# A change to a kernel

A Trainium2 kernel in Tile for eight cores. Each change is traced through the code before it is run; then its result is given, and at the end why.

## The inputs

From the reference program:

~~~python
kernel_name = 'mk_adj_resnorm_d4_adj_r2_d38b7b'
~~~

The reference program's inputs, by name, type and shape, before any split over the cores:

~~~text
x: bfloat16 [4096, 128]
adj: bfloat16 [4096, 4096]
L0_gnn_W1: bfloat16 [128, 128]
L0_gnn_b1: bfloat16 [128]
L0_gnn_W2: bfloat16 [128, 128]
L0_gnn_b2: bfloat16 [128]
L1_gnn_Wq: bfloat16 [128, 128]
L1_gnn_bq: bfloat16 [128]
L1_gnn_Wk: bfloat16 [128, 128]
L1_gnn_bk: bfloat16 [128]
L1_gnn_Wv: bfloat16 [128, 128]
L1_gnn_bv: bfloat16 [128]
L1_gnn_Ws: bfloat16 [128, 128]
L1_gnn_bs: bfloat16 [128]
L1_gnn_Wb: bfloat16 [384, 1]
L2_gnn_W: bfloat16 [128, 128]
L2_gnn_b: bfloat16 [128]
L3_gnn_d_list: bfloat16 [3, 4096]
L3_gnn_weight: bfloat16 [128, 128]
L3_gnn_filt: bfloat16 [3, 4096]
L3_gnn_bias: bfloat16 [128]
~~~

## The kernel

This version passes the check below. Parts that the changes do not touch are left out, as marked.

~~~python
from contextlib import ExitStack
from concourse import mybir
import concourse.bass as bass
from concourse.masks import make_identity
AF = mybir.ActivationFunctionType
OP = mybir.AluOpType
bf = mybir.dt.bfloat16
f32 = mybir.dt.float32
f16 = mybir.dt.float16
u32 = mybir.dt.uint32
i32 = mybir.dt.int32
AX = mybir.AxisListType
ALL = ("core_a", "core_b", "hbm")
GRP = [list(range(8))]
NS = 96
# ... lines 16 to 22 left out
def kernel(tc, ins, outs):
# ... lines 24 to 26 left out
    V, S, G, T = nc.vector, nc.scalar, nc.gpsimd, nc.tensor
    out = outs[0]
    def bcast(ap1, p=128):
        return ap1.unsqueeze(0).to_broadcast([p, ap1.shape[0]])
    def U(r, it):
        return (it // 2) * 16 + r * 2 + it % 2
    with ExitStack() as es0:
        P = es0.enter_context(tc.sbuf_pool(name="per", bufs=1))
        W = es0.enter_context(tc.sbuf_pool(name="wk", bufs=2))
        PA = es0.enter_context(tc.psum_pool(name="pa", bufs=2))
        PB = es0.enter_context(tc.psum_pool(name="pb", bufs=4))
        def big(dt=f32):
# ... lines 39 to 44 stand in the diff
                        for k, (d, s) in enumerate(pairs)]
                for k, (d, s) in enumerate(pairs):
                    cc.wait_inc(cc.sems[k], incs[k], acquire=[d])
        E = es0.enter_context(tc.sbuf_pool(name="early", bufs=1))
        an = [E.tile([128, 4096], bf, name=f"an{t}", tag=f"an{t}") for t in range(4)]
        av = [a[:].rearrange("p (r c f) -> p r f c", r=8, f=4) for a in an]
        Ar = A[:, :].rearrange("(p t) j -> t p j", t=4)
        pid = nc.scalar.partition_id()
        xl = P.tile([128, 4, 128], bf, name="xl")
        nc.scalar.dma_start(out=xl[:], in_=x[bass.ds(pid * 512, 512), :].rearrange("(p t) d -> p t d", t=4))
        for t in range(4):
            for g in range(2):
                nc.sync.dma_start(out=an[t][:, g * 2048:(g + 1) * 2048], in_=Ar[t, :, g * 2048:(g + 1) * 2048])
        def loadw(name):
# ... lines 59 to 75 stand in the diff
        make_identity(nc, idf[:])
        idb = P.tile([128, 128], bf, name="idb")
        V.tensor_copy(idb[:], idf[:])
        idh = P.tile([128, 128], f16, name="idh")
        V.tensor_copy(idh[:], idf[:])
        onef = P.tile([128, 128], f32, name="onef")
# ... lines 82 to 90 stand in the diff
        iob = P.tile([128, 128], bf, name="iob")
# ... lines 92 to 130 stand in the diff
        for it in range(4):
# ... lines 132 to 137 stand in the diff
                for hf in range(2):
                    for n in range(16):
                        T.matmul(ps[hf][:, 0:256], lhsT=ys[c][:, n // 2, (n % 2) * 128:(n % 2) * 128 + 128],
# ... lines 141 to 149 stand in the diff
        V.tensor_copy(b1f[:], cb[:])
        zl = P.tile([128, 512], f16, name="zl", tag="h1")
        z2 = P.tile([128, 512], f32, name="z2", tag="gC")
        zd = P.tile([128, 512], f16, name="zd", tag="h2")
        sql = P.tile([64, 512], f16, name="sql", tag="h3")
        def zpost(hf, ps):
            sl = slice(hf * 256, (hf + 1) * 256)
            u1 = W.tile([128, 256], f16, name="u1", tag="t5")
            S.copy(u1[:], ps)
            pz = sm()
            T.matmul(pz[:, 0:256], lhsT=W1[:], rhs=u1[:], start=True, stop=True)
            zt = W.tile([128, 256], f32, name="zt", tag="t1")
# ... lines 162 to 196 stand in the diff
                    for h in range(2):
                        o = pt[:, h * 512:(h + 1) * 512]
# ... lines 199 to 278 stand in the diff
        kt = P.tile([128, 512], bf, name="kt", tag="h4")
# ... lines 280 to 285 stand in the diff
            u2 = W.tile([128, 256], bf, name="u2", tag="t5")
            S.copy(u2[:], ps)
            po = sm()
            pre = W.tile([128, 2, 128], f32, name="pre")
            for k in range(2):
# ... lines 291 to 297 stand in the diff
            S.copy(x1t[:, sl], pt[:, 0:256])
            pk = sm()
            T.matmul(pk[:, 0:256], lhsT=Wk[:], rhs=x1t[:, sl], start=True, stop=True)
            V.tensor_scalar(kt[:, sl], pk[:, 0:256], b1f[:, 1:2], None, OP.add)
# ... lines 302 to 409 stand in the diff
        kna = P.tile([128, 8, 4], f32, name="kna")
        exchange([(kna[:], nrm[:, 1, :])])
        V.tensor_reduce(nrm[:, 1, :], kna[:].rearrange("p r h -> p h r"), axis=AX.X, op=OP.max)
        pn = sm()
        for k in range(2):
            T.transpose(pn[0:4, k * 128:(k + 1) * 128], nrm[:, k, :], idf[:])
        m2 = P.tile([4, 2], f32, name="m2")
        V.tensor_reduce(m2[:], pn[0:4, 0:256].rearrange("p (k c) -> p k c", k=2), axis=AX.X, op=OP.max)
        V.tensor_mul(m2[:, 0:1], m2[:, 0:1], m2[:, 1:2])
        T.transpose(pn[0:1, 256:260], m2[:, 0:1], idf[0:4, 0:4])
        bd = P.tile([1, 4], f32, name="bd")
        V.tensor_scalar(bd[:], pn[0:1, 256:260], QK_BOUND * QK_BOUND, None, OP.is_le)
        bm = P.tile([1, 2], f32, name="bm")
        V.tensor_reduce(bm[:, 0:1], bd[:], axis=AX.X, op=OP.min)
# ... lines 424 to 480 stand in the diff
            V.tensor_add(tot[:], acc[hf][:, 0:264].rearrange("p (a c) -> p a c", a=8),
                         pvd[:, hf * 2:hf * 2 + 2, :, :].rearrange("p a h c -> p (a h) c"))
            dn = W.tile([128, 8], f32, name="dn")
            V.tensor_scalar(dn[:], tot[:, :, 32], 0.0, None, OP.is_equal)
            V.tensor_add(dn[:], dn[:], tot[:, :, 32])
            V.reciprocal(dn[:], dn[:])
            for k in range(2):
                V.tensor_mul(ob[:, hf * 2 + k, :].rearrange("p (c h) -> p h c", h=4), tot[:, k * 4:k * 4 + 4, 0:32],
# ... lines 489 to 493 left out
        x2 = P.tile([128, 4, 128], f32, name="x2", tag="gB")
        x2b = P.tile([128, 4, 128], bf, name="x2b", tag="h1")
        x3 = P.tile([128, 4, 128], f32, name="x3", tag="gC")
        x3b = P.tile([128, 4, 128], bf, name="x3b", tag="h4")
        n1 = P.tile([128, 4, 128], bf, name="n1", tag="h2")
        vs = P.tile([128, 4, 128], bf, name="vs", tag="h3")
        x4 = P.tile([128, 4, 128], bf, name="x4", tag="h0")
        blx = P.tile([128, 4], f32, name="blx")
        for it in range(4):
            tm = W.tile([128, 128], f32, name="tmg")
            V.tensor_tensor_reduce(tm[:], xr[:, it, :], wbx[:], 1.0, 0.0, OP.mult, OP.add, blx[:, it:it + 1])
        for hf in range(2):
            tl = slice(hf * 2, hf * 2 + 2)
            blo = W.tile([128, 2], f32, name="blo")
            for k in range(2):
                tm = W.tile([128, 128], f32, name="tmg")
                V.tensor_tensor_reduce(tm[:], ob[:, hf * 2 + k, :], wbo[:], 1.0, 0.0, OP.mult, OP.add, blo[:, k:k + 1])
# ... lines 511 to 516 stand in the diff
            V.tensor_sub(df[:], xr[:, tl, :], ob[:, tl, :])
            sm1 = W.tile([128, 2, 128], f32, name="sm1", tag="t2")
            V.tensor_add(sm1[:], ob[:, tl, :], x1[:, tl, :])
# ... lines 520 to 560 stand in the diff
        amul(xchg(x3b), l3a)
        V.tensor_add(x3[:], x3[:], rb[:, 4:5, :].to_broadcast([128, 4, 128]))
        def l3b(hf, ps):
            tl = slice(hf * 2, hf * 2 + 2)
            uu = W.tile([128, 256], f32, name="uuf", tag="t3")
            S.copy(uu[:], ps)
            po = sm()
            for k in range(2):
# ... lines 569 to 575 stand in the diff
        for c in range(2):
            nc.sync.dma_start(out=ov_[:, :, c * 256:(c + 1) * 256], in_=fin[c][:])
~~~

## The check

Each version is built for the chip and then run in the instruction-level simulator with its race detector on. The run must end, and the outputs must be finite and agree with the reference within bounds. A version can fail by a data race, a semaphore race, a deadlock, NaN or inf, wrong values, a read of memory that it has not written, or a refusal by the build. The simulator fills memory that was never written with NaN and refuses most reads of bytes that still belong to an earlier tile. Tile gives a tile its slot at its first write; tiles of one tag take their slots in the order in which the code first writes them, while other ready work may be reordered; a deadlock over slots is found when the kernel is built. The race detector takes semaphore waits and drains, with what follows from them, as order. Queue order serves between TensorE's matmuls and transposes, except in the row-tile case below; on another engine it does not order a compute instruction's write after an earlier compute instruction's read, whatever the distance. It also counts as data races, when nothing orders them, two engines on one PSUM bank and 32-partition quadrant, reads included; two matmuls from different row tiles of one tiling mode into one bank and quadrant; and two Pool instructions in which different Q7 cores both read or both write the same 16 partitions, the cores being counted from each operand's start partition. A wait on an engine's compute instruction covers its earlier compute instructions. Most reads of SBUF or PSUM bytes last written under another tensor's name are refused, padding included.

## Change 1, to the kernel above

~~~diff
--- before.py
+++ after.py
@@ -39,6 +39,8 @@
             return PA.tile([128, 1024 if dt == f32 else 2048], dt, name="bigps", tag="big")
         def sm(dt=f32):
             return PB.tile([128, 512 if dt == f32 else 1024], dt, name="smps", tag="sm")
+        def rpow(dst, src, mat):
+            G.tensor_tensor(out=dst, in0=src, in1=mat, op=OP.pow)
         def exchange(pairs):
             with tc.collective(replica_groups=GRP, shared_outs=[d for d, _ in pairs], sems=len(pairs)) as cc:
                 incs = [cc.remote_dma_broadcast_einops(d, s, remote_sem=cc.sems[k], repeat="R p f -> S p R f")
@@ -59,17 +61,18 @@
             w = P.tile([128, 128], bf, name=name)
             nc.sync.dma_start(out=w[:], in_=ins[name][:, :])
             return w
+        K = es0.enter_context(tc.sbuf_pool(name="topk", bufs=1))
         W1, W2, Wq, Wk, Wv, Ws, WL2, WL3 = [loadw(n) for n in (
             "L0_gnn_W1", "L0_gnn_W2", "L1_gnn_Wq", "L1_gnn_Wk", "L1_gnn_Wv", "L1_gnn_Ws", "L2_gnn_W", "L3_gnn_weight")]
         cb = P.tile([128, 2], bf, name="cb")
         for k, n in enumerate(("L0_gnn_b1", "L1_gnn_bk")):
             nc.sync.dma_start(out=cb[:, k:k + 1], in_=ins[n][:].unsqueeze(1))
-        rb = P.tile([128, 7, 128], bf, name="rb")
+        rb = P.tile([128, 8, 128], bf, name="rb")
         for k, n in enumerate(("L0_gnn_b2", "L1_gnn_bv", "L1_gnn_bs", "L2_gnn_b", "L3_gnn_bias", "L1_gnn_bq", "L1_gnn_bk")):
             nc.sync.dma_start(out=rb[:, k, :], in_=bcast(ins[n][:]))
         wb = P.tile([128, 3, 128], bf, name="wb")
         nc.sync.dma_start(out=wb[:].rearrange("p a b -> p (a b)"), in_=bcast(ins["L1_gnn_Wb"][:, :].rearrange("a b -> (a b)")))
-        dl = P.tile([3, 2, 512], bf, name="dl")
+        dl = P.tile([3, 2, 512], bf, name="dl", tag="xg")
         nc.sync.dma_start(out=dl[:, 0, :], in_=ins["L3_gnn_d_list"][:, :])
         nc.sync.dma_start(out=dl[:, 1, :], in_=ins["L3_gnn_filt"][:, :])
         idf = P.tile([128, 128], f32, name="idf")
@@ -82,9 +85,13 @@
         V.memset(onef[:], 1.0)
         oneb = P.tile([128, 128], bf, name="oneb")
         V.memset(oneb[:], 1.0)
-        eps = P.tile([128, 1], f32, name="eps")
-        V.memset(eps[:], 1e-5)
-        io = P.tile([128, 128], f32, name="io")
+        mhalf = P.tile([128, 4], f32, name="mhalf")
+        V.memset(mhalf[:], -0.5)
+        phalf = P.tile([128, 4], f32, name="phalf")
+        V.memset(phalf[:], 0.5)
+        warm = P.tile([128, 1], f32, name="warm")
+        S.activation(warm[:], onef[:, 0:1], AF.Exp)
+        io = P.tile([128, 128], f32, name="io", tag="oq")
         G.iota(io[:], pattern=[[1, 128]], base=0, channel_multiplier=0, allow_small_or_imprecise_dtypes=True)
         ioc = P.tile([128, 1], f32, name="ioc")
         G.iota(ioc[:], pattern=[[0, 1]], base=0, channel_multiplier=1, allow_small_or_imprecise_dtypes=True)
@@ -92,39 +99,60 @@
         V.tensor_copy(iob[:], io[:])
         upb = P.tile([128, 128], bf, name="upb")
         V.tensor_scalar(upb[:], io[:], ioc[:, 0:1], None, OP.is_gt)
+        iorep = K.tile([128, NS, 32], bf, name="iorep", tag="ts1")
+        V.tensor_copy(iorep[:], iob[:, 0:NS].unsqueeze(2).to_broadcast([128, NS, 32]))
         sqw = P.tile([128, 128], f16, name="sqw")
         V.memset(sqw[:], 0.0)
         V.memset(sqw[0:1, :], -16.0)
         V.memset(sqw[32:33, :], -16.0)
         vt = P.tile([128, 4, 4, 33], bf, name="vt")
         G.memset(vt[:, :, :, 32:33], 1.0)
+        pidv = nc.vector.partition_id()
         at = P.tile([128, 32, 512], bf, name="at")
         rs = P.tile([128, 4], f32, name="rs")
         d1 = P.tile([128, 4], f32, name="d1")
-        lnd = P.tile([128, 4], f32, name="lnd")
         yl = P.tile([128, 4, 128], f16, name="yl", tag="h0")
-        y1 = [W.tile([128, 8, 256], f16, name=f"ex{c}", tag=f"ex{c}") for c in range(2)]
-        for it in range(4):
+        y1 = [W.tile([128, 8, 128], f16, name=f"y1{t}", tag=f"y{t}", bufs=1) for t in range(4)]
+        cns = P.tile([128, 4, 32], f32, name="cns", tag="oh")
+        for it in range(4):
+            isl = slice(it * 128, (it + 1) * 128)
             for g in range(2):
                 pt = big(bf)
                 for b in range(16):
                     ch, r, k = b // 8, g * 4 + (b % 8) // 2, b % 2
                     T.transpose(pt[:, b * 128:(b + 1) * 128], av[it][:, r, 2 * ch + k, :], idb[:])
                 for ch in range(2):
-                    o = at[:, ch * 16 + g * 8:ch * 16 + g * 8 + 8, it * 128:(it + 1) * 128]
+                    o = at[:, ch * 16 + g * 8:ch * 16 + g * 8 + 8, isl]
                     i_ = pt[:, ch * 1024:(ch + 1) * 1024].rearrange("p (k c) -> p k c", k=8)
                     if ch == 0:
                         V.tensor_copy(o, i_)
                     else:
                         S.copy(o, i_)
             pr = sm()
-            for u in range(32):
-                T.matmul(pr[:, 0:1], lhsT=at[:, u, it * 128:(it + 1) * 128], rhs=oneb[:, 0:1], start=u == 0, stop=u == 31)
+            for n in range(32):
+                u = (n // 8 % 2) * 16 + n // 16 * 8 + n % 8
+                T.matmul(pr[:, 0:1], lhsT=at[:, u, isl], rhs=oneb[:, 0:1], start=n == 0, stop=n == 31)
             V.tensor_copy(rs[:, it:it + 1], pr[:, 0:1])
-            S.activation(lnd[:, it:it + 1], rs[:, it:it + 1], AF.Ln)
-            S.activation(d1[:, it:it + 1], lnd[:, it:it + 1], AF.Exp, scale=-0.5)
-            V.tensor_scalar_mul(yl[:, it, :], xl[:, it, :], d1[:, it:it + 1])
-        exchange([(y1[c][:], yl[:, 2 * c:2 * c + 2, :].rearrange("p k d -> p (k d)")) for c in range(2)])
+            rpow(d1[:, it:it + 1], rs[:, it:it + 1], mhalf[:, 0:1])
+            S.mul(yl[:, it, :], xl[:, it, :], d1[:, it:it + 1])
+            exchange([(y1[it][:], yl[:, it, :])])
+        for it in range(4):
+            isl = slice(it * 128, (it + 1) * 128)
+            for g in range(2):
+                mt = K.tile([128, 16, 128], bf, name=f"mt{it}{g}", tag=f"za{g}")
+                V.tensor_scalar(mt[:], at[:, g * 16:(g + 1) * 16, isl], 0.0, None, OP.not_equal)
+                pc = sm()
+                for k in range(16):
+                    T.matmul(pc[:, k:k + 1], lhsT=mt[:, k, :], rhs=oneb[:, 0:1], start=True, stop=True)
+                V.tensor_copy(cns[:, it, g * 16:(g + 1) * 16], pc[:, 0:16])
+        dsc = P.tile([3, 512], f32, name="dsc", tag="oht")
+        V.tensor_mul(dsc[:], dl[:, 0, :], dl[:, 0, :])
+        V.tensor_mul(dsc[:], dsc[:], dl[:, 1, :])
+        psc = sm()
+        for it in range(4):
+            T.matmul(psc[:, it:it + 1], lhsT=dsc[:].rearrange("j (p t) -> j t p", t=4)[:, it, :], rhs=onef[0:3, 0:1], start=True, stop=True)
+        scl = P.tile([128, 4], f32, name="scl")
+        V.tensor_copy(scl[:], psc[:, 0:4])
         pd = sm()
         dg = P.tile([128, 4, 128], f32, name="dg", tag="gA")
         dbc = P.tile([128, 512], f32, name="dbc", tag="gB")
@@ -132,6 +160,17 @@
             V.tensor_scalar_mul(dg[:, it, :], idf[:], d1[:, it:it + 1])
             T.matmul(pd[:, it * 128:(it + 1) * 128], lhsT=onef[:], rhs=dg[:, it, :], start=True, stop=True)
         S.copy(dbc[:], pd[:])
+        def amul4(ys, extra, post):
+            ps = [sm(), sm()]
+            for t in range(4):
+                for hf in range(2):
+                    for r in range(8):
+                        T.matmul(ps[hf][:, 0:256], lhsT=ys[t][:, r, 0:128], rhs=at[:, U(r, t), hf * 256:(hf + 1) * 256],
+                                 start=t == 0 and r == 0, stop=t == 3 and r == 7 and extra is None)
+                    if t == 3:
+                        if extra is not None:
+                            extra(hf, ps[hf])
+                        post(hf, ps[hf][:, 0:256])
         def amul(ys, post):
             ps = [sm(), sm()]
             for c in range(2):
@@ -141,9 +180,37 @@
                                  rhs=at[:, c * 16 + n, hf * 256:(hf + 1) * 256], start=c == 0 and n == 0, stop=c == 1 and n == 15)
                     if c == 1:
                         post(hf, ps[hf][:, 0:256])
-        K = es0.enter_context(tc.sbuf_pool(name="topk", bufs=1))
+        dv = P.tile([128, 4], f32, name="dv")
+        dnz = P.tile([128, 4], f32, name="dnz")
+        for it in range(4):
+            blk = an[it][:, bass.ds(pidv * 512, 512)].rearrange("p (c f) -> p f c", f=4)[:, it, :]
+            dm = W.tile([128, 128], bf, name="dm", tag="t5")
+            V.tensor_tensor_reduce(dm[:], blk, idb[:], 1.0, 0.0, OP.mult, OP.add, dv[:, it:it + 1])
+            V.tensor_sub(blk, blk, dm[:])
+        V.tensor_scalar(dnz[:], dv[:], 0.0, None, OP.not_equal)
+        for it in range(4):
+            col = cns[:, it, bass.ds(pidv * 2 + U(0, it), 1)]
+            V.tensor_sub(col, col, dnz[:, it:it + 1])
+        fl = P.tile([128, 128], bf, name="fl")
+        V.tensor_scalar(fl[:], cns[:].rearrange("p a b -> p (a b)"), 1.0, None, OP.min)
+        pp = sm()
+        T.matmul(pp[:, 0:128], lhsT=upb[:], rhs=fl[:], start=True, stop=False)
+        for it in range(1, 4):
+            for i2 in range(it):
+                T.matmul(pp[:, it * 32:(it + 1) * 32], lhsT=oneb[:], rhs=fl[:, i2 * 32:(i2 + 1) * 32], start=False, stop=it == 3 and i2 == 2)
+        ptot = sm()
+        for it in range(4):
+            T.matmul(ptot[:, 0:32], lhsT=oneb[:], rhs=fl[:, it * 32:(it + 1) * 32], start=it == 0, stop=it == 3)
+        pos1 = P.tile([128, 128], f32, name="pos1", tag="oq")
+        V.scalar_tensor_tensor(pos1[:], pp[:, 0:128], 1.0, fl[:], OP.add, OP.mult)
+        posm = P.tile([128, 128], bf, name="posm")
+        V.tensor_scalar(posm[:], pos1[:], 256.0, -1.0, OP.min, OP.add)
+        totm = P.tile([128, 1], f32, name="totm")
+        V.tensor_reduce(totm[:], ptot[:, 0:32], axis=AX.X, op=OP.max)
+        sel = [P.tile([128, NS, 32], bf, name=f"sel{it}") for it in range(4)]
+        def mksel(it):
+            V.tensor_tensor(sel[it][:], iorep[:], posm[:, it * 32:(it + 1) * 32].unsqueeze(1).to_broadcast([128, NS, 32]), OP.is_equal)
         sqa = [K.tile([128, 8, 256], f16, name=f"sqa{c}", tag=f"sqa{c}") for c in range(2)]
-        za = [K.tile([128, 8, 256], f16, name=f"za{c}", tag=f"za{c}") for c in range(2)]
         for c in range(2):
             G.memset(sqa[c][64:128, :, :], 0.0)
         b1f = P.tile([128, 2], f32, name="b1f")
@@ -162,35 +229,42 @@
             V.tensor_mul(zt[:], pz[:, 0:256], dbc[:, sl])
             V.tensor_scalar(zt[:], zt[:], b1f[:, 0:1], None, OP.add)
             V.scalar_tensor_tensor(zl[:, sl], zt[:], 0.1, zt[:], OP.mult, OP.max)
-            V.tensor_mul(z2[:, sl], zl[:, sl], zl[:, sl])
+            S.activation(z2[:, sl], zl[:, sl], AF.Square)
             pq = sm()
             T.matmul(pq[0:64, 0:256], lhsT=onef[:, 0:64], rhs=z2[:, sl], start=True, stop=True)
             V.tensor_scalar_mul(sql[:, sl], pq[0:64, 0:256], 1.0 / 16)
             V.scalar_tensor_tensor(sql[32:64, sl], pq[32:64, 0:256], 1.0 / 16, sql[32:64, sl], OP.mult, OP.subtract)
             S.mul(zd[:, sl], zl[:, sl], 2.0)
-        amul(y1, zpost)
+        mksel(0)
+        amul4(y1, None, zpost)
+        za = [K.tile([128, 8, 256], f16, name=f"za{c}", tag=f"za{c}") for c in range(2)]
         pairs = []
         for c in range(2):
             sl = slice(c * 256, (c + 1) * 256)
             pairs += [(za[c][:], zl[:, sl]), (sqa[c][0:64, :, :], sql[:, sl])]
         exchange(pairs)
+        for it in range(1, 4):
+            mksel(it)
         psq = sm()
         for it in range(4):
             T.matmul(psq[:, it:it + 1], lhsT=z2[:, it * 128:(it + 1) * 128], rhs=onef[:, 0:1], start=True, stop=True)
         sqn = P.tile([128, 4], f32, name="sqn")
         V.tensor_copy(sqn[:], psq[:, 0:4])
+        top2 = P.tile([128, 4, 16], f32, name="top2")
         top = P.tile([128, 4, 8], f32, name="top")
         idx = P.tile([128, 4, 8], u32, name="idx")
-        jx = P.tile([128, 4, 8], u32, name="jx")
+        jx = P.tile([128, 4, 4], u32, name="jx")
         xg = P.tile([128, 16, 128], bf, name="xg", tag="xg")
         se = P.tile([128, 4, 4], f32, name="se")
         d2 = P.tile([128, 4], f32, name="d2")
         y2l = P.tile([128, 4, 129], f16, name="y2l")
-        y2 = [P.tile([128, 8, 129], f16, name=f"y2{t}", tag=f"y2{t}") for t in range(4)]
+        y2 = [W.tile([128, 8, 129], f16, name=f"y2{t}", tag=f"y{t}", bufs=1) for t in range(4)]
         ipf = P.tile([128, 4, 4], f32, name="ipf")
         iqf = P.tile([128, 4, 4], f32, name="iqf")
-        for it in range(4):
-            ts_ = K.tile([128, 8, 4, 128], f32, name=f"ts{it}", tag=f"ts{it % 2}")
+        tss = {}
+        def scores(it):
+            ts_ = K.tile([128, 16, 256], f32, name=f"ts{it}", tag=f"ts{it % 2}")
+            tss[it] = ts_
             for c in range(2):
                 for q in range(2):
                     pt = big()
@@ -199,80 +273,122 @@
                         r = q * 4 + h * 2
                         T.matmul(o, lhsT=zd[:, it * 128:(it + 1) * 128], rhs=za[c][:, r:r + 2, :], start=True, stop=False)
                         T.matmul(o, lhsT=sqw[:], rhs=sqa[c][:, r:r + 2, :], start=False, stop=True)
-                    S.copy(ts_[:, q * 4:q * 4 + 4, 2 * c:2 * c + 2, :], pt[:].rearrange("p (r k c) -> p r k c", r=4, k=2))
-            tsf = ts_[:].rearrange("p a b c -> p (a b c)")
-            V.max(top[:, it, :], tsf)
-            V.max_index(idx[:, it, :], top[:, it, :], tsf)
+                    dst = ts_[:, c * 8 + q * 4:c * 8 + q * 4 + 4, :].rearrange("p a b -> p (a b)")
+                    if it == 0 and q == 1:
+                        V.tensor_copy(dst, pt[:])
+                    else:
+                        S.copy(dst, pt[:])
+        def chain(it):
             sv = W.tile([128, 4], f32, name="sv")
             V.tensor_scalar(sv[:], top[:, it, 0:4], sqn[:, it:it + 1], -1.0, OP.subtract, OP.mult)
             V.tensor_scalar(sv[:], sv[:], 0.0, 1e-10, OP.max, OP.add)
             sr = W.tile([128, 4], f32, name="sr")
-            S.activation(sr[:], sv[:], AF.Ln)
-            S.activation(sr[:], sr[:], AF.Exp, scale=0.5)
+            rpow(sr[:], sv[:], phalf[:])
             ss = W.tile([128, 1], f32, name="ss")
             S.activation(se[:, it, :], sr[:], AF.Exp, scale=-0.5, accum_out=ss[:])
-            S.activation(ss[:], ss[:], AF.Ln, bias=rs[:, it:it + 1])
-            S.activation(d2[:, it:it + 1], ss[:], AF.Exp, scale=-0.5)
+            G.tensor_tensor(out=ss[:], in0=ss[:], in1=rs[:, it:it + 1], op=OP.add)
+            rpow(d2[:, it:it + 1], ss[:], mhalf[:, 0:1])
+            S.mul(y2l[:, it, 0:128], xl[:, it, :], d2[:, it:it + 1])
             S.copy(y2l[:, it, 128:129], d2[:, it:it + 1])
-            S.mul(y2l[:, it, 0:128], xl[:, it, :], d2[:, it:it + 1])
-            exchange([(y2[it][:], y2l[:, it, :])])
-            ja, jb, jc = [W.tile([128, 8], u32, name=f"j{n}") for n in "abc"]
-            V.tensor_scalar(ja[:], idx[:, it, :], 127, None, OP.bitwise_and)
-            V.tensor_copy(ipf[:, it, :], ja[:, 0:4])
-            V.tensor_scalar(jb[:], idx[:, it, :], 7, None, OP.logical_shift_right)
-            V.tensor_copy(iqf[:, it, :], jb[:, 0:4])
-            V.tensor_scalar(ja[:], ja[:], 2, None, OP.logical_shift_left)
-            V.tensor_scalar(jb[:], jb[:], 3, None, OP.bitwise_and)
-            V.tensor_scalar(jc[:], idx[:, it, :], 0xE00, None, OP.bitwise_and)
+        def rows(it):
+            ja, jb, jc, jd = [W.tile([128, 4], u32, name=f"j{n}") for n in "abcd"]
+            i4 = idx[:, it, 0:4]
+            V.tensor_scalar(ja[:], i4, 127, 2, OP.bitwise_and, OP.logical_shift_left)
+            V.tensor_scalar(jb[:], i4, 7, 1, OP.logical_shift_right, OP.bitwise_and)
+            V.tensor_scalar(jc[:], i4, 1, 0xE00, OP.logical_shift_left, OP.bitwise_and)
+            V.tensor_scalar(jd[:], i4, 10, 2, OP.logical_shift_right, OP.bitwise_and)
             V.tensor_tensor(ja[:], ja[:], jb[:], OP.bitwise_or)
+            V.tensor_tensor(jc[:], jc[:], jd[:], OP.bitwise_or)
             V.tensor_tensor(jx[:, it, :], ja[:], jc[:], OP.bitwise_or)
             for r in range(4):
                 G.indirect_dma_start(out=xg[:, it * 4 + r, :], out_offset=None, in_=x[:, :],
                                      in_offset=bass.IndirectOffsetOnAxis(ap=jx[:, it, r:r + 1], axis=0))
+            V.tensor_scalar(jb[:], i4, 127, None, OP.bitwise_and)
+            V.tensor_copy(ipf[:, it, :], jb[:])
+            V.tensor_scalar(jd[:], i4, 7, None, OP.logical_shift_right)
+            V.tensor_copy(iqf[:, it, :], jd[:])
         oht = P.tile([128, 16, 128], f16, name="oht", tag="oht")
-        for it in range(4):
+        oq = P.tile([128, 16, 32], f32, name="oq", tag="gA")
+        def onehots(it):
             pt = sm(f16)
             for r in range(4):
-                oh = W.tile([128, 128], f16, name="oh")
+                oh = W.tile([128, 128], f16, name="oh", tag="ohw")
                 V.tensor_scalar(oh[:], iob[:], ipf[:, it, r:r + 1], None, OP.is_equal)
                 T.transpose(pt[:, r * 128:(r + 1) * 128], oh[:], idh[:])
+                V.tensor_scalar(oq[:, it * 4 + r, :], iob[:, 0:32], iqf[:, it, r:r + 1], None, OP.is_equal)
             S.copy(oht[:, it * 4:it * 4 + 4, :], pt[:, 0:512].rearrange("p (k c) -> p k c", k=4))
-        oq = P.tile([128, 16, 32], f32, name="oq", tag="gA")
-        for n in range(16):
-            V.tensor_scalar(oq[:, n, :], iob[:, 0:32], iqf[:, n // 4, n % 4:n % 4 + 1], None, OP.is_equal)
-        d2h = P.tile([128, 8, 4], f16, name="d2h")
+        scores(0)
+        for it in range(4):
+            tsf = tss[it][:].rearrange("p a b -> p (a b)")
+            if it == 0:
+                for c in range(2):
+                    V.max(top2[:, it, c * 8:(c + 1) * 8], tsf[:, c * 2048:(c + 1) * 2048])
+                V.max(top[:, it, :], top2[:, it, :])
+            else:
+                V.max(top[:, it, :], tsf)
+            if it < 3:
+                scores(it + 1)
+            chain(it)
+            exchange([(y2[it][:], y2l[:, it, :])])
+            V.max_index(idx[:, it, :], top[:, it, :], tsf)
+            rows(it)
+            onehots(it)
+        mselh = [P.tile([128, 16, NS], bf, name=f"msel{c}") for c in range(2)]
+        for g in range(8):
+            pm = sm()
+            for k in range(4):
+                u = g * 4 + k
+                ch, r, kk = u // 16, (u % 16) // 2, u % 2
+                for it in range(4):
+                    T.matmul(pm[:, k * NS:(k + 1) * NS], lhsT=av[it][:, r, 2 * ch + kk, :], rhs=sel[it][:, :, u], start=it == 0, stop=it == 3)
+            S.activation(mselh[g // 4][:, g % 4 * 4:g % 4 * 4 + 4, :].rearrange("p a b -> p (a b)"), pm[:, 0:4 * NS], AF.Sign)
+            if g % 4 == 3:
+                mf = mselh[g // 4][:].rearrange("p a b -> p (a b)")
+                S.activation(mf, mf, AF.Square)
+        seltt = [E.tile([NS, 8, 512], bf, name=f"selt{t}", tag=f"an{t}") for t in range(4)]
+        for u2 in range(16):
+            pt = sm(bf)
+            for n in range(8):
+                u, it = u2 * 2 + n // 4, n % 4
+                T.transpose(pt[0:NS, n * 128:(n + 1) * 128], sel[it][:, :, u], idb[:])
+            S.copy(seltt[u2 // 4][:, u2 % 4 * 2:u2 % 4 * 2 + 2, :].rearrange("p a b -> p (a b)"), pt[0:NS, :])
+        d2h = P.tile([128, 2, 8, 2], f16, name="d2h")
         for t in range(4):
-            V.tensor_copy(d2h[:, :, t], y2[t][:, :, 128])
+            V.tensor_copy(d2h[:, t // 2, :, t % 2], y2[t][:, :, 128])
         pl = sm()
         for n in range(16):
-            T.matmul(pl[:, n * 32:(n + 1) * 32], lhsT=oht[:, n, :], rhs=d2h[:].rearrange("p a b -> p (a b)"), start=True, stop=True)
+            T.matmul(pl[:, n * 32:(n + 1) * 32], lhsT=oht[:, n, :], rhs=d2h[:].rearrange("p a b c -> p (a b c)"), start=True, stop=True)
         V.tensor_mul(oq[:], oq[:], pl[:].rearrange("p (n c) -> p n c", n=16))
         d2g = P.tile([128, 16], f32, name="d2g")
         V.tensor_reduce(d2g[:], oq[:], axis=AX.X, op=OP.add)
         co = P.tile([128, 16], f32, name="co")
         V.tensor_mul(co[:], se[:].rearrange("p a b -> p (a b)"), d2g[:])
-        st = P.tile([128, 4, 128], f16, name="st", tag="h0")
-        for it in range(4):
-            acc = W.tile([128, 128], f32, name="acc")
-            V.tensor_scalar_mul(acc[:], xg[:, it * 4, :], co[:, it * 4:it * 4 + 1])
-            for r in range(1, 4):
-                o = acc[:] if r < 3 else st[:, it, :]
-                V.scalar_tensor_tensor(o, xg[:, it * 4 + r, :], co[:, it * 4 + r:it * 4 + r + 1], acc[:], OP.mult, OP.add)
-        def ln(pre, dsts):
+        dco = P.tile([128, 16, 128], f16, name="dco", tag="oht")
+        for n in range(16):
+            if n % 4 == 3:
+                S.mul(dco[:, n, :], idh[:], co[:, n:n + 1])
+            else:
+                V.tensor_scalar_mul(dco[:, n, :], idh[:], co[:, n:n + 1])
+        def ln(pre, dst, late=None):
             mv = W.tile([128, 2, 2], f32, name="mv")
             for k in range(2):
                 bs = W.tile([128, 6], f32, name="bs")
                 V.bn_stats(bs[:], pre[:, k, :])
                 V.bn_aggr(mv[:, k, :], bs[:])
-            rl = W.tile([128, 2], f32, name="rl")
-            S.activation(rl[:], mv[:, :, 1], AF.Ln, bias=eps[:, 0:1])
+            ve = W.tile([128, 2], f32, name="ve")
+            V.tensor_scalar_add(ve[:], mv[:, :, 1], 1e-5)
             rstd = W.tile([128, 2], f32, name="rstd")
-            S.activation(rstd[:], rl[:], AF.Exp, scale=-0.5)
-            for dst in dsts:
-                for k in range(2):
-                    V.tensor_scalar(dst[:, k, :], pre[:, k, :], mv[:, k, 0:1], rstd[:, k:k + 1], OP.subtract, OP.mult)
+            rpow(rstd[:], ve[:], mhalf[:, 0:2])
+            for d in (dst, late):
+                if d is not None:
+                    for k in range(2):
+                        V.tensor_scalar(d[:, k, :], pre[:, k, :], mv[:, k, 0:1], rstd[:, k:k + 1], OP.subtract, OP.mult)
         xb = P.tile([128, 4, 128], f32, name="xb", tag="gC")
         V.tensor_add(xb[:], xl[:], rb[:, 0:1, :].to_broadcast([128, 4, 128]))
+        rbs = P.tile([128, 8, 128], bf, name="rbs")
+        V.tensor_scalar_mul(rbs[:], rb[:], 1.0 / 128)
+        def bias_mm(ps, k):
+            T.matmul(ps, lhsT=oneb[:], rhs=rbs[:, k, :], start=True, stop=False)
         x1 = P.tile([128, 4, 128], f32, name="x1")
         x1b = P.tile([128, 4, 128], bf, name="x1b", tag="h1")
         x1t = P.tile([128, 512], bf, name="x1t", tag="h2")
@@ -280,6 +396,11 @@
         kn = P.tile([128, 4, 128], bf, name="kn")
         qn = P.tile([128, 4, 128], bf, name="qn")
         xr = P.tile([128, 4, 128], f32, name="xr")
+        def l0extra(hf, ps):
+            for k in range(2):
+                for r in range(4):
+                    n = (hf * 2 + k) * 4 + r
+                    T.matmul(ps[:, k * 128:(k + 1) * 128], lhsT=xg[:, n, :], rhs=dco[:, n, :], start=False, stop=k == 1 and r == 3)
         def l0post(hf, ps):
             sl = slice(hf * 256, (hf + 1) * 256)
             tl = slice(hf * 2, hf * 2 + 2)
@@ -291,7 +412,7 @@
                 it = hf * 2 + k
                 T.matmul(po[:, k * 128:(k + 1) * 128], lhsT=u2[:, k * 128:(k + 1) * 128], rhs=W2[:], start=True, stop=True)
                 V.scalar_tensor_tensor(pre[:, k, :], po[:, k * 128:(k + 1) * 128], d2[:, it:it + 1], xb[:, it, :], OP.mult, OP.add)
-            ln(pre[:], [x1b[:, tl, :], x1[:, tl, :]])
+            ln(pre[:], x1b[:, tl, :], x1[:, tl, :])
             pt = sm(bf)
             for k in range(2):
                 T.transpose(pt[:, k * 128:(k + 1) * 128], x1b[:, hf * 2 + k, :], idb[:])
@@ -302,108 +423,94 @@
             pv = sm()
             for k in range(2):
                 s2 = slice((hf * 2 + k) * 128, (hf * 2 + k + 1) * 128)
-                T.matmul(pv[:, k * 128:(k + 1) * 128], lhsT=x1t[:, s2], rhs=Wv[:], start=True, stop=True)
-                V.tensor_add(vt[:, hf * 2 + k, :, 0:32], pv[:, k * 128:(k + 1) * 128].rearrange("p (h c) -> p h c", h=4),
-                             rb[:, 1, :].rearrange("p (h c) -> p h c", h=4))
-        ps2 = [sm(), sm()]
-        for t in range(4):
-            for hf in range(2):
-                for r in range(8):
-                    T.matmul(ps2[hf][:, 0:256], lhsT=y2[t][:, r, 0:128], rhs=at[:, U(r, t), hf * 256:(hf + 1) * 256],
-                             start=t == 0 and r == 0, stop=False)
-        for hf in range(2):
-            for k in range(2):
-                T.matmul(ps2[hf][:, k * 128:(k + 1) * 128], lhsT=st[:, hf * 2 + k, :], rhs=idh[:], start=False, stop=k == 1)
-            l0post(hf, ps2[hf][:, 0:256])
-        ka = [W.tile([128, 8, 256], bf, name=f"ka{c}", tag=f"ex{c}") for c in range(2)]
-        va = [P.tile([128, 8, 264], bf, name=f"va{c}") for c in range(2)]
+                bias_mm(pv[:, k * 128:(k + 1) * 128], 1)
+                T.matmul(pv[:, k * 128:(k + 1) * 128], lhsT=x1t[:, s2], rhs=Wv[:], start=False, stop=True)
+            S.copy(vt[:, tl, :, 0:32], pv[:, 0:256].rearrange("p (k h c) -> p k h c", k=2, h=4))
+        amul4(y2, l0extra, l0post)
+        ka = [K.tile([128, 8, 256], bf, name=f"ka{c}", tag=f"za{c}") for c in range(2)]
+        va = [K.tile([128, 8, 264], bf, name=f"va{c}", tag=f"sqa{c}") for c in range(2)]
         pairs = []
         for c in range(2):
             pairs += [(ka[c][:], kt[:, c * 256:(c + 1) * 256]), (va[c][:], vt[:, 2 * c:2 * c + 2, :, :].rearrange("p a h c -> p (a h c)"))]
         exchange(pairs)
-        pk, pq, px = sm(), sm(), sm()
-        for it in range(4):
-            sl = slice(it * 128, (it + 1) * 128)
-            T.matmul(pq[:, sl], lhsT=x1t[:, sl], rhs=Wq[:], start=True, stop=True)
-        for it in range(4):
-            sl = slice(it * 128, (it + 1) * 128)
-            T.matmul(pk[:, sl], lhsT=x1t[:, sl], rhs=Wk[:], start=True, stop=True)
-        for it in range(4):
-            sl = slice(it * 128, (it + 1) * 128)
-            T.matmul(px[:, sl], lhsT=x1t[:, sl], rhs=Ws[:], start=True, stop=True)
-        def badd(o, p, k):
-            V.tensor_add(o[:], p[:].rearrange("p (t c) -> p t c", t=4), rb[:, k:k + 1, :].to_broadcast([128, 4, 128]))
-        qf = P.tile([128, 4, 128], f32, name="qf", tag="gB")
-        badd(qf, pq, 5)
-        S.mul(qn[:], qf[:], 32.0 ** -0.5)
-        badd(kn, pk, 6)
-        badd(xr, px, 2)
-        pidv = nc.vector.partition_id()
-        cnt = sm()
-        for it in range(4):
-            for g in range(4):
-                mt = W.tile([128, 8, 128], bf, name="mt")
-                V.tensor_scalar(mt[:], at[:, g * 8:(g + 1) * 8, it * 128:(it + 1) * 128], 0.0, None, OP.not_equal)
-                for k in range(8):
-                    c = it * 32 + g * 8 + k
-                    T.matmul(cnt[:, c:c + 1], lhsT=mt[:, k, :], rhs=oneb[:, 0:1], start=True, stop=True)
-        cns = P.tile([128, 4, 32], f32, name="cns")
-        V.tensor_copy(cns[:].rearrange("p a b -> p (a b)"), cnt[:, 0:128])
-        dv = P.tile([128, 4], f32, name="dv")
-        dnz = P.tile([128, 4], f32, name="dnz")
-        for it in range(4):
-            blk = an[it][:, bass.ds(pidv * 512, 512)].rearrange("p (c f) -> p f c", f=4)[:, it, :]
-            dm = W.tile([128, 128], bf, name="dm")
-            V.tensor_tensor_reduce(dm[:], blk, idb[:], 1.0, 0.0, OP.mult, OP.add, dv[:, it:it + 1])
-            V.tensor_sub(blk, blk, dm[:])
-        V.tensor_scalar(dnz[:], dv[:], 0.0, None, OP.not_equal)
-        for it in range(4):
-            col = cns[:, it, bass.ds(pidv * 2 + U(0, it), 1)]
-            V.tensor_sub(col, col, dnz[:, it:it + 1])
-        fl = P.tile([128, 128], bf, name="fl")
-        V.tensor_scalar(fl[:], cns[:].rearrange("p a b -> p (a b)"), 1.0, None, OP.min)
-        pp = sm()
-        T.matmul(pp[:, 0:128], lhsT=upb[:], rhs=fl[:], start=True, stop=False)
-        for it in range(1, 4):
-            for i2 in range(it):
-                T.matmul(pp[:, it * 32:(it + 1) * 32], lhsT=oneb[:], rhs=fl[:, i2 * 32:(i2 + 1) * 32], start=False, stop=it == 3 and i2 == 2)
-        ptot = sm()
-        for it in range(4):
-            T.matmul(ptot[:, 0:32], lhsT=oneb[:], rhs=fl[:, it * 32:(it + 1) * 32], start=it == 0, stop=it == 3)
-        posm = P.tile([128, 128], f32, name="posm")
-        V.scalar_tensor_tensor(posm[:], pp[:, 0:128], 1.0, fl[:], OP.add, OP.mult)
-        V.tensor_scalar(posm[:], posm[:], -1.0, None, OP.add)
-        totm = P.tile([128, 1], f32, name="totm")
-        V.tensor_reduce(totm[:], ptot[:, 0:32], axis=AX.X, op=OP.max)
-        selh = [K.tile([128, 2, 32, NS], bf, name=f"sel{c}", tag=f"ts{c}") for c in range(2)]
-        sel = [selh[it // 2][:, it % 2, :, :] for it in range(4)]
-        for it in range(4):
-            for u in range(32):
-                eng = G if it == 3 else V
-                eng.tensor_scalar(sel[it][:, u, :], iob[:, 0:NS], posm[:, it * 32 + u:it * 32 + u + 1], None, OP.is_equal)
-        mselh = [K.tile([128, 16, NS], bf, name=f"msel{c}", tag=f"za{c}") for c in range(2)]
+        def proj(w, k):
+            ps = sm()
+            for it in range(4):
+                sl = slice(it * 128, (it + 1) * 128)
+                bias_mm(ps[:, sl], k)
+                T.matmul(ps[:, sl], lhsT=x1t[:, sl], rhs=w[:], start=False, stop=True)
+            return ps[:].rearrange("p (t c) -> p t c", t=4)
+        S.mul(qn[:], proj(Wq, 5), 32.0 ** -0.5)
+        qs = K.tile([128, 8, 4 * NS], bf, name="qs", tag="ts0")
         for g in range(8):
-            pm = sm()
+            pq = sm()
+            for it in range(4):
+                T.matmul(pq[:, 0:4 * NS].rearrange("p (k s) -> p k s", k=4), lhsT=qn[:, it, :],
+                         rhs=sel[it][:, :, g * 4:g * 4 + 4].rearrange("p s k -> p k s"), start=it == 0, stop=it == 3)
+            if g % 2:
+                V.tensor_copy(qs[:, g, :], pq[:, 0:4 * NS])
+            else:
+                S.copy(qs[:, g, :], pq[:, 0:4 * NS])
+        acc = [sm(), sm()]
+        pbs = {}
+        def att_scores(g):
+            pb = P.tile([128, 4, 4, NS], bf, name=f"pb{g}", tag=("xg", "oht")[g % 2])
+            pbs[g] = pb
+            scs = [big(), big()]
             for k in range(4):
                 u = g * 4 + k
-                ch, r, kk = u // 16, (u % 16) // 2, u % 2
-                for it in range(4):
-                    T.matmul(pm[:, k * NS:(k + 1) * NS], lhsT=av[it][:, r, 2 * ch + kk, :], rhs=sel[it][:, u, :], start=it == 0, stop=it == 3)
-            sg = W.tile([128, 4 * NS], bf, name="sg", tag="t1")
-            S.activation(sg[:], pm[:, 0:4 * NS], AF.Sign)
-            S.activation(mselh[g // 4][:, g % 4 * 4:g % 4 * 4 + 4, :].rearrange("p a b -> p (a b)"), sg[:], AF.Square)
-        seltt = [E.tile([NS, 8, 512], bf, name=f"selt{t}", tag=f"an{t}") for t in range(4)]
-        for u2 in range(16):
-            pt = sm(bf)
-            for n in range(8):
-                u, it = u2 * 2 + n // 4, n % 4
-                T.transpose(pt[0:NS, n * 128:(n + 1) * 128], sel[it][:, u, :], idb[:])
-            eng = S.copy if u2 % 4 else V.tensor_copy
-            eng(seltt[u2 // 4][:, u2 % 4 * 2:u2 % 4 * 2 + 2, :].rearrange("p a b -> p (a b)"), pt[0:NS, :])
-        sq1 = P.tile([128, 4, 4, 32], f32, name="sq1", tag="y20")
+                c, n = u // 16, u % 16
+                for h in range(4):
+                    hs = slice(h * 32, (h + 1) * 32)
+                    b = (h % 2) * 512 + k * NS
+                    T.matmul(scs[h // 2][:, b:b + NS], lhsT=ka[c][hs, n // 2, (n % 2) * 128:(n % 2) * 128 + 128],
+                             rhs=qs[hs, g, k * NS:(k + 1) * NS], start=True, stop=True)
+            for hp in range(2):
+                eb = W.tile([128, 2, 4 * NS], bf, name=f"eb{g}{hp}", tag=f"y{hp + g % 2 * 2}", bufs=1)
+                S.activation(eb[:], scs[hp][:].rearrange("p (h c) -> p h c", h=2)[:, :, 0:4 * NS], AF.Exp)
+                V.tensor_mul(pb[:, hp * 2:hp * 2 + 2, :, :].rearrange("p h k s -> p h (k s)"), eb[:],
+                             mselh[g // 4][:, g % 4 * 4:g % 4 * 4 + 4, :].rearrange("p k s -> p (k s)").unsqueeze(1).to_broadcast([128, 2, 4 * NS]))
+        def att_values(g):
+            pb = pbs[g]
+            for k2 in range(2):
+                po = sm()
+                for k in range(2):
+                    u = g * 4 + k2 * 2 + k
+                    c, n = u // 16, u % 16
+                    for h in range(4):
+                        T.matmul(po[0:NS, k * 132 + h * 33:k * 132 + h * 33 + 33], lhsT=pb[:, h, k2 * 2 + k, :],
+                                 rhs=va[c][:, n // 2, (n % 2) * 132 + h * 33:(n % 2) * 132 + h * 33 + 33], start=True, stop=True)
+                ov = W.tile([NS, 264], bf, name="ov")
+                if k2:
+                    V.tensor_copy(ov[:], po[0:NS, 0:264])
+                else:
+                    S.copy(ov[:], po[0:NS, 0:264])
+                for k in range(2):
+                    u = g * 4 + k2 * 2 + k
+                    for it in range(4):
+                        T.matmul(acc[it // 2][:, (it % 2) * 132:(it % 2) * 132 + 132], lhsT=seltt[u // 8][:, u % 8, it * 128:(it + 1) * 128],
+                                 rhs=ov[:, k * 132:(k + 1) * 132], start=u == 0 and it % 2 == 0, stop=u == 31 and it % 2 == 1,
+                                 skip_group_check=True)
+        att_scores(0)
+        for g in range(8):
+            if g < 7:
+                att_scores(g + 1)
+            att_values(g)
+        V.tensor_copy(kn[:], proj(Wk, 6))
+        S.copy(xr[:], proj(Ws, 2))
+        qk = K.tile([128, 4, 4, 32], f32, name="qk", tag="ts1")
+        V.tensor_mul(qk[:].rearrange("p a h c -> p (a h c)"), qn[:].rearrange("p a b -> p (a b)"), kn[:].rearrange("p a b -> p (a b)"))
+        sd = P.tile([128, 4, 4], f32, name="sd")
+        V.tensor_reduce(sd[:].rearrange("p a h -> p (a h)"), qk[:].rearrange("p a h c -> p (a h) c"), axis=AX.X, op=OP.add)
+        S.activation(sd[:], sd[:], AF.Exp)
+        V.tensor_mul(sd[:], sd[:], dnz[:].unsqueeze(2).to_broadcast([128, 4, 4]))
+        pvd = P.tile([128, 4, 4, 33], f32, name="pvd", tag="gA")
+        V.tensor_mul(pvd[:].rearrange("p a h c -> p (a h) c"), vt[:].rearrange("p a h c -> p (a h) c"),
+                     sd[:].rearrange("p a h -> p (a h)").unsqueeze(2).to_broadcast([128, 16, 33]))
         nrm = P.tile([128, 2, 4], f32, name="nrm")
         for k, srct in enumerate((qn, kn)):
             tq = W.tile([128, 16], f32, name="tq")
+            sq1 = K.tile([128, 4, 4, 32], f32, name=f"sq1{k}", tag="ts1")
             V.tensor_mul(sq1[:].rearrange("p a h c -> p (a h c)"), srct[:].rearrange("p a b -> p (a b)"), srct[:].rearrange("p a b -> p (a b)"))
             V.tensor_reduce(tq[:], sq1[:].rearrange("p a h c -> p (a h) c"), axis=AX.X, op=OP.add)
             V.tensor_reduce(nrm[:, k, :], tq[:].rearrange("p (a h) -> p h a", a=4), axis=AX.X, op=OP.max)
@@ -424,57 +531,6 @@
         V.tensor_scalar(bm[:, 1:2], totm[0:1, :], float(NS), None, OP.is_le)
         fi = P.tile([1, 1], i32, name="fi")
         V.tensor_mul(fi[:], bm[:, 0:1], bm[:, 1:2])
-        qk = P.tile([128, 4, 4, 32], f32, name="qk", tag="y21")
-        V.tensor_mul(qk[:].rearrange("p a h c -> p (a h c)"), qn[:].rearrange("p a b -> p (a b)"), kn[:].rearrange("p a b -> p (a b)"))
-        sd = P.tile([128, 4, 4], f32, name="sd")
-        V.tensor_reduce(sd[:].rearrange("p a h -> p (a h)"), qk[:].rearrange("p a h c -> p (a h) c"), axis=AX.X, op=OP.add)
-        S.activation(sd[:], sd[:], AF.Exp)
-        V.tensor_mul(sd[:], sd[:], dnz[:].unsqueeze(2).to_broadcast([128, 4, 4]))
-        pvd = P.tile([128, 4, 4, 33], f32, name="pvd", tag="gA")
-        V.tensor_mul(pvd[:].rearrange("p a h c -> p (a h) c"), vt[:].rearrange("p a h c -> p (a h) c"),
-                     sd[:].rearrange("p a h -> p (a h)").unsqueeze(2).to_broadcast([128, 16, 33]))
-        qsh = [K.tile([128, 4, 4 * NS], bf, name=f"qs{c}", tag=f"sqa{c}") for c in range(2)]
-        for g in range(8):
-            pq = sm()
-            for it in range(4):
-                T.matmul(pq[:, 0:4 * NS], lhsT=qn[:, it, :], rhs=sel[it][:, g * 4:g * 4 + 4, :], start=it == 0, stop=it == 3)
-            if g % 2:
-                V.tensor_copy(qsh[g // 4][:, g % 4, :], pq[:, 0:4 * NS])
-            else:
-                S.copy(qsh[g // 4][:, g % 4, :], pq[:, 0:4 * NS])
-        acc = [sm(), sm()]
-        for g in range(8):
-            pb = P.tile([128, 4, 4, NS], bf, name=f"pb{g}", tag=("xg", "oht")[g % 2])
-            scs = [big(), big()]
-            for k in range(4):
-                u = g * 4 + k
-                c, n = u // 16, u % 16
-                for h in range(4):
-                    hs = slice(h * 32, (h + 1) * 32)
-                    b = (h % 2) * 512 + k * NS
-                    T.matmul(scs[h // 2][:, b:b + NS], lhsT=ka[c][hs, n // 2, (n % 2) * 128:(n % 2) * 128 + 128],
-                             rhs=qsh[g // 4][hs, g % 4, k * NS:(k + 1) * NS], start=True, stop=True)
-            for hp in range(2):
-                eb = P.tile([128, 2, 4 * NS], bf, name=f"eb{g}{hp}", tag=f"y2{2 + hp}")
-                S.activation(eb[:], scs[hp][:].rearrange("p (h c) -> p h c", h=2)[:, :, 0:4 * NS], AF.Exp)
-                V.tensor_mul(pb[:, hp * 2:hp * 2 + 2, :, :].rearrange("p h k s -> p h (k s)"), eb[:],
-                             mselh[g // 4][:, g % 4 * 4:g % 4 * 4 + 4, :].rearrange("p k s -> p (k s)").unsqueeze(1).to_broadcast([128, 2, 4 * NS]))
-            for k2 in range(2):
-                po = sm()
-                for k in range(2):
-                    u = g * 4 + k2 * 2 + k
-                    c, n = u // 16, u % 16
-                    for h in range(4):
-                        T.matmul(po[0:NS, k * 132 + h * 33:k * 132 + h * 33 + 33], lhsT=pb[:, h, k2 * 2 + k, :],
-                                 rhs=va[c][:, n // 2, (n % 2) * 132 + h * 33:(n % 2) * 132 + h * 33 + 33], start=True, stop=True)
-                ov = W.tile([NS, 264], bf, name="ov")
-                V.tensor_copy(ov[:], po[0:NS, 0:264])
-                for k in range(2):
-                    u = g * 4 + k2 * 2 + k
-                    for it in range(4):
-                        T.matmul(acc[it // 2][:, (it % 2) * 132:(it % 2) * 132 + 132], lhsT=seltt[u // 8][:, u % 8, it * 128:(it + 1) * 128],
-                                 rhs=ov[:, k * 132:(k + 1) * 132], start=u == 0 and it % 2 == 0, stop=u == 31 and it % 2 == 1,
-                                 skip_group_check=True)
         ob = P.tile([128, 4, 128], f32, name="ob", tag="gE")
         for hf in range(2):
             tot = W.tile([128, 8, 33], f32, name="tot", tag="t3")
@@ -511,6 +567,8 @@
             V.tensor_add(blo[:], blo[:], blx[:, tl])
             be = W.tile([128, 2], f32, name="be")
             S.activation(be[:], blo[:], AF.Exp, scale=-1.0)
+            if hf == 1:
+                S.activation(warm[:], be[:, 0:1], AF.Silu)
             V.tensor_scalar_add(be[:], be[:], 1.0)
             V.reciprocal(be[:], be[:])
             df = W.tile([128, 2, 128], f32, name="df", tag="t1")
@@ -520,41 +578,35 @@
             pre = W.tile([128, 2, 128], f32, name="pre")
             for k in range(2):
                 V.scalar_tensor_tensor(pre[:, k, :], df[:, k, :], be[:, k:k + 1], sm1[:, k, :], OP.mult, OP.add)
-            ln(pre[:], [x2b[:, tl, :], x2[:, tl, :]])
+            ln(pre[:], x2b[:, tl, :], x2[:, tl, :])
+        nx = [0]
         def xchg(loc):
-            ys = [W.tile([128, 8, 256], bf, name=f"ex{c}", tag=f"ex{c}") for c in range(2)]
+            nx[0] += 1
+            ys = [K.tile([128, 8, 256], bf, name=f"ex{nx[0]}{c}", tag=f"{('sqa', 'za')[nx[0] % 2]}{c}") for c in range(2)]
             exchange([(ys[c][:], loc[:, 2 * c:2 * c + 2, :].rearrange("p k d -> p (k d)")) for c in range(2)])
             return ys
-        def wmul(ps, w, hf):
+        def wmul(ps, w, bias=None):
             uu = W.tile([128, 256], bf, name="uu", tag="t5")
             S.copy(uu[:], ps)
             po = sm()
             for k in range(2):
-                T.matmul(po[:, k * 128:(k + 1) * 128], lhsT=uu[:, k * 128:(k + 1) * 128], rhs=w[:], start=True, stop=True)
+                if bias is not None:
+                    bias_mm(po[:, k * 128:(k + 1) * 128], bias)
+                T.matmul(po[:, k * 128:(k + 1) * 128], lhsT=uu[:, k * 128:(k + 1) * 128], rhs=w[:], start=bias is None, stop=True)
             return po[:, 0:256].rearrange("p (k c) -> p k c", k=2)
         def swish(po, dst):
-            hh = W.tile([128, 2, 128], f32, name="hh", tag="t3")
-            V.tensor_add(hh[:], po, rb[:, 3:4, :].to_broadcast([128, 2, 128]))
-            S.activation(dst, hh[:], AF.Silu)
-        amul(xchg(x2b), lambda hf, ps: swish(wmul(ps, WL2, hf), n1[:, hf * 2:hf * 2 + 2, :]))
+            S.activation(dst, po, AF.Silu)
+        amul(xchg(x2b), lambda hf, ps: swish(wmul(ps, WL2, 3), n1[:, hf * 2:hf * 2 + 2, :]))
         def l2b(hf, ps):
             tl = slice(hf * 2, hf * 2 + 2)
             n2 = W.tile([128, 2, 128], f32, name="n2", tag="t2")
-            swish(wmul(ps, WL2, hf), n2[:])
+            swish(wmul(ps, WL2, 3), n2[:])
             pre = W.tile([128, 2, 128], f32, name="pre")
             V.tensor_add(pre[:], n2[:], x2[:, tl, :])
-            ln(pre[:], [x3b[:, tl, :], x3[:, tl, :]])
+            ln(pre[:], x3b[:, tl, :], x3[:, tl, :])
         amul(xchg(n1), l2b)
-        dsc = P.tile([3, 512], f32, name="dsc", tag="gE")
-        V.tensor_mul(dsc[:], dl[:, 0, :], dl[:, 0, :])
-        V.tensor_mul(dsc[:], dsc[:], dl[:, 1, :])
-        psc = sm()
-        for it in range(4):
-            T.matmul(psc[:, it:it + 1], lhsT=dsc[:].rearrange("j (p t) -> j t p", t=4)[:, it, :], rhs=onef[0:3, 0:1], start=True, stop=True)
-        scl = P.tile([128, 4], f32, name="scl")
-        V.tensor_copy(scl[:], psc[:, 0:4])
         def l3a(hf, ps):
-            po = wmul(ps, WL3, hf)
+            po = wmul(ps, WL3)
             for k in range(2):
                 it = hf * 2 + k
                 V.tensor_scalar_mul(vs[:, it, :], po[:, k, :], scl[:, it:it + 1])
@@ -569,7 +621,7 @@
                 T.transpose(po[:, k * 128:(k + 1) * 128], uu[:, k * 128:(k + 1) * 128], idf[:])
             pre = W.tile([128, 2, 128], f32, name="pre")
             V.tensor_add(pre[:], po[:, 0:256].rearrange("p (k c) -> p k c", k=2), x3[:, tl, :])
-            ln(pre[:], [x4[:, tl, :]])
+            ln(pre[:], x4[:, tl, :])
         amul(xchg(vs), l3b)
         fin = xchg(x4)
         ov_ = out[:, :].rearrange("(r p f) d -> p r (f d)", r=8, f=4)
~~~

### Trace

1. Hunks in order.
- `rpow` is added: `G.tensor_tensor` with `OP.pow`.
- Pool `K` opens earlier. `rb` grows from 7 to 8 rows. `dl` joins tag `xg`.
- `mhalf`, `phalf` and `warm` replace `eps`; `io` joins tag `oq`.
- `iorep` goes on `ts1`. `y1` becomes four tiles on `y0..y3` with `bufs=1`. Exchanges run per `it`.
- The counts (`mt`, `cns`), `dsc` and `scl` move up; `amul4` is new.
- The mask, `fl`, `posm` and `sel` parts move up. `sel` becomes `[128, NS, 32]` in `P`.
- The score layout becomes `[c*8+r, k*128+p]`, with a new index decode, `top2` and a pipelined loop.
- `mselh`, `seltt` and `dco` move. `rbs` and `bias_mm` are new.
- Values, q, k and skip projections take their bias through the PE. `qs` goes on `ts0`; `ka`/`va` go on `za`/`sqa`.
- Attention is split into `att_scores` and `att_values`. `qk` and `sq1` go on `ts1`.
- `xchg` alternates `za`/`sqa`, `wmul` takes a bias, and a Silu is warmed.

2. `rpow` operands. `rs`, `sv`, `ve`, `mhalf` and `phalf` are all SBUF, so the Trainium skill's ban on GpSimd in PSUM is kept. Shapes match: `[128,1]` with `mhalf[:, 0:1]`, `[128,4]` with `phalf[:]`, `[128,2]` with `mhalf[:, 0:2]`. Both constants are filled by `V.memset`. Whether Pool accepts `pow` is something the Trainium skill does not say; no printed line contradicts it.

3. Is row 7 of `rb` ever written? The tile is now `rb = P.tile([128, 8, 128], bf, name="rb")`. Its writer is `for k, n in enumerate(("L0_gnn_b2", "L1_gnn_bv", "L1_gnn_bs", "L2_gnn_b", "L3_gnn_bias", "L1_gnn_bq", "L1_gnn_bk"))` with `out=rb[:, k, :]`. First trip k=0 is `b2`, the middle trip k=3 is `L2_gnn_b`, and the last trip k=6 is `L1_gnn_bk`. Seven names write elements 0 to 895 of 1024 per partition. Elements 896 to 1023 (256 bytes) get nothing here.
 The next DMA writes `wb`, not `rb`. The other printed uses of `rb` are reads: `rb[:, 0:1, :]` in `xb`, `rb[:, 4:5, :]` in the last layer, and the one that step 4 takes up.
 The left-out line groups stand before the pool exists (16 to 22, 24 to 26) or after `ob` (489 to 493), so none can supply the row before step 4's read.

4. Does anything read that row? Yes: `V.tensor_scalar_mul(rbs[:], rb[:], 1.0 / 128)`. The source is the full tile, so VectorE reads all 1024 elements, row 7 included. `rb` has its own tag in a `bufs=1` pool, so no earlier use of the slot under that name filled it. `bias_mm` later uses rows 1, 2, 3, 5 and 6 only, so `rbs[:, 7, :]` reaches no output. The read itself remains, and it is unconditional on every core and schedule.

5. Space, since sums are large. Padding each tag to 32 bytes, the printed `P` tags come to 107136 bytes: `at` 32768, four `sel` 24576, `mselh` 6144, `oht` 4096, `xg` 4096, the five `h` tags 5120, the four `g` tags 8256, and the rest. `E` is 4×8192 = 32768. `K` is 2×16384 + 2×4096 + 2×4224 = 49408. `W` is about 21248, of which `y0..y3` take 8320. The sum is 210560. The usual limit is about 208 KiB, about 212,800 bytes, which leaves about 2,200 bytes for tiles in left-out lines; `wbx` and `wbo` as two fp32 rows would take 1024. It fits on what is printed.

6. Slots on `ts`. `iorep` holds `ts1` until `mksel(3)`, which stands before `scores(0)`. In trip 0, `scores(1)` takes `ts1`, already free. In trip 1, `scores(2)` needs `ts0`, last read by `V.max_index(idx[:, 0, :], ...)` in trip 0. Trip 2 is alike on `ts1`. Then `qs` follows `ts2` on `ts0`, and `qk`, `sq10`, `sq11` follow `ts3` on `ts1`, each read before the next is written. No cycle.

7. Decode. With i = c·2048 + r·256 + k·128 + p, the row wanted is r·512 + p·4 + 2c + k. `ja` gives 4p, `jb` gives bit 7 = k, `jc` is i<<1 masked 0xE00 = r·512, and `jd` is bit 11 moved to bit 1 = 2c. For i = 4095: 508 + 1 + 3584 + 2 = 4095, right. `iqf` is i>>7 = 16c + 2r + k, and `d2h[:, t // 2, :, t % 2]` flattens the same way.

8. PSUM. In `amul4`, two `sm` slots hold the sums; `l0post` takes `po` and `pt`, and `pk` follows after `po` is read into `pre`. Four slots suffice. In attention `acc` holds two and `po` rotates on the other two. `bias_mm` starts a column range and its matmul follows at once. The skill's PSUM page says a `first_mm` clears bits over the bank, not data, so the finished neighbouring range stays intact.

9. Reused tags. `dl` is last read by `dsc`, before `xg` is gathered. `oht` ends at `pl` before `dco`, and `dco` ends in `l0extra` before odd `pb`. `pos1` follows `io`, whose readers `iob` and `upb` stand earlier. `posm` holds integers up to 255 in bf16, exact, and -1 for absent. These close.

10. The `pr` order: n=0 gives u=0, n=8 gives 16, n=16 gives 8, n=31 gives 31. All 32 are covered once, with start at n=0 and stop at n=31.

11. Weighing. Only the read of `rb[:, 7, :]` fails, and it does so on every schedule. It happens between the top-k loop and layer 0. Since row 7 of `rbs` feeds no matmul, wrong values would not follow; the event is a read of never-written bytes, which the simulator holds as NaN. A report as NaN is the near alternative, but the cause is an uninitialised read. Support for `pow` on Pool is the remaining unknown. The forecast is a refusal at `V.tensor_scalar_mul(rbs[:], rb[:], 1.0 / 128)`.

Verdict before the run: it reads memory that it has not written, or goes out of bounds (chance of passing: 7 in 100).

### Result

The version read memory that it had not written, or went out of bounds.

~~~text
concourse.bass_interp.WorkerFailure: Worker process crashed during simulation: 1 (exit code 1), 2 (exit code 1), 4 (exit code 1), 5 (exit code 1), 7 (exit code 1), 8 (exit code 1)
Worker 1 raised RuntimeError: Attempt to read data for sbuf tensor rb_147 (id: 20) accessed memory that's partially uninitialized
(The other workers' errors are in this exception's `raised`, and on stderr.)
~~~

## Trying a fix

Steps 3 and 4 found this fault. The message's `rb_147`, "partially uninitialized" on worker 1, is the tile `rb`, whose row 7 no DMA writes and which `rbs` reads whole. The repair has to stop that read; declaring seven rows again in `rb` and `rbs` does it, since no printed use needs an eighth.

~~~diff
--- before.py
+++ after.py
@@ -68,5 +68,5 @@
         for k, n in enumerate(("L0_gnn_b1", "L1_gnn_bk")):
             nc.sync.dma_start(out=cb[:, k:k + 1], in_=ins[n][:].unsqueeze(1))
-        rb = P.tile([128, 8, 128], bf, name="rb")
+        rb = P.tile([128, 7, 128], bf, name="rb")
         for k, n in enumerate(("L0_gnn_b2", "L1_gnn_bv", "L1_gnn_bs", "L2_gnn_b", "L3_gnn_bias", "L1_gnn_bq", "L1_gnn_bk")):
             nc.sync.dma_start(out=rb[:, k, :], in_=bcast(ins[n][:]))
@@ -386,5 +386,5 @@
         xb = P.tile([128, 4, 128], f32, name="xb", tag="gC")
         V.tensor_add(xb[:], xl[:], rb[:, 0:1, :].to_broadcast([128, 4, 128]))
-        rbs = P.tile([128, 8, 128], bf, name="rbs")
+        rbs = P.tile([128, 7, 128], bf, name="rbs")
         V.tensor_scalar_mul(rbs[:], rb[:], 1.0 / 128)
         def bias_mm(ps, k):
~~~

With seven rows, the seven bias DMAs fill `rb` completely, so the scaling into `rbs` reads only written bytes, and `bias_mm` uses rows 1, 2, 3, 5 and 6. Both tiles shrink, so space cannot get worse. The remaining risk is a fault that the stop hid: the attention slots, the partial-sum banks, tag reuse on `y0` to `y3`, or a race in the later exchanges. The patch itself adds no new order or count. Chance of passing: 77 in 100.

The patched version passed the check.

The run confirms that the shape fault was the only one that the check found: the patched version passed, though it was not run on a chip. The patch cures the fault, since the unwritten row no longer exists; it adds no order and gives up only a spare row that nothing used. The two hunks were tested together, so neither is proven alone.

## Why change 1 failed

The deciding rule comes from the check and the message: a VectorE read that takes in never-written bytes of its tile is refused, even where nothing made from them reaches an output. Before the change seven names filled seven rows, and the printed reads of `rb` took chosen rows, not the whole tile.

On a chip only the checker objects, by the code: row 7 of `rbs` would hold arbitrary values, yet no `bias_mm` call uses it. Not run on a chip.

The trace in hindsight. Steps 3 and 4 decided it, and both hold.

Step 1 is false in saying that `dco` moves: the version before the change has no `dco`; it is new and, with `l0extra`, replaces `st`.

Step 8 is incomplete on `l0post`: that function also takes `pv = sm()`, so it allocates `po`, `pt`, `pk` and `pv`, four tiles beside the two sums, in the slots that the sums leave free. Its conclusion that four slots suffice holds.

The patched version differs from the failing one only in the two shapes, so its pass settles the doubt about `pow` on Pool for the build and simulator, and likewise bears out steps 6 and 8 on slots and PSUM. The space doubt of step 5 is settled by the failing version itself, which was built and reached the simulator; the patched one needs 256 bytes less per partition in each of `rb` and `rbs`, 512 in all. Step 5's total counted printed tiles only, so the need of the left-out lines stayed open there.

To carry over. When a tile gains a row, count the writes that fill it against the new shape, and check whether any instruction reads a part that no write fills, as one that takes the whole tile does.
